# A change to a kernel

A Trainium2 kernel in raw Bass. Each change is traced through the code before it is run; then its result is given, and at the end why.

## The inputs

From the reference program:

~~~python
kernel_name = 'mk_cond_seq_d2_seqx_r4_830f2a'
~~~

The reference program's inputs, by name, type and shape:

~~~text
x: float32 [8, 512, 256]
cond_256: float32 [8, 64]
L0_cond_attn_gamma_w: float32 [256, 64]
L0_cond_attn_beta_w: float32 [256, 64]
L0_cond_W_q: float32 [256, 256]
L0_cond_W_k: float32 [256, 256]
L0_cond_W_v: float32 [256, 256]
L0_cond_W_o: float32 [256, 256]
L0_cond_attn_alpha_w: float32 [256, 64]
L0_cond_ffn_gamma_w: float32 [256, 64]
L0_cond_ffn_beta_w: float32 [256, 64]
L0_cond_gate_w: float32 [1024, 256]
L0_cond_hidden_w: float32 [1024, 256]
L0_cond_out_w: float32 [256, 1024]
L0_cond_out_b: float32 [256]
L0_cond_ffn_alpha_w: float32 [256, 64]
L1_cond_norm_w: float32 [256, 64]
L1_cond_up_w: float32 [2048, 256]
L1_cond_down_w: float32 [256, 1024]
~~~

## The kernel

This version passes the check below. Parts that the changes do not touch are left out, as marked.

~~~python
from contextlib import ExitStack
import concourse.bass as bass
from concourse import mybir
F32 = mybir.dt.float32
F32R = mybir.dt.float32r
F16 = mybir.dt.float16
BF16 = mybir.dt.bfloat16
ALU = mybir.AluOpType
ACT = mybir.ActivationFunctionType
AX_X = mybir.AxisListType.X
P = 128
EPS = 1e-6
QUANT_EPS = 1e-5
ROUND = 12582912.0
def build(nc, x, cond, w, out):
    B, S, D = x.shape
    C = cond.shape[1]
    F = w["gate_w"].shape[0]
    H = 16
    DH = D // H
    SCALE = (H / D) ** 0.5
    KD = D // P
    KF = F // P
    TT = S // P
    HT = P // DH
    NPART = 3
    KROWS = 6 * DH
    VW = 2 * DH
    Q_PARTS = (0, 1, 2, 0, 1, 0)
    K_PARTS = (0, 0, 0, 1, 1, 2)
# ... lines 31 to 33 left out
    T_SQ1, T_XN1, T_XT1, T_H1, T_HH1, T_HL1 = 1, 2, 3, 4, 5, 5
    T_QK, T_V = (7, 8, 10, 11), (12, 13)
    T_MAX = 18
    GROUP = 4
    T_TURN = [T_MAX + 2 * GROUP * (g + 1) for g in range(H // GROUP)]
# ... lines 39 to 53 left out
    NG = H // GROUP
# ... lines 55 to 58 left out
    W_TURN = {T_XT1: (0, 3), T_QK[1]: (3, 8), T_QK[2]: (8, 9)}
    W_HI = {T_HH1: (0, 3), T_QK[1] + 2: (3, 8), T_QK[3] + 1: (8, 9)}
    W_LO = {T_HH1: (0, 3), T_QK[1] + 2: (3, 8), T_QK[3] + 2: (8, 9)}
    for n in range(4):
        W_TURN[T_MAX + n] = W_HI[T_MAX + n] = W_LO[T_MAX + n] = (9 + n, 10 + n)
    with ExitStack() as ctx:
# ... lines 65 to 70 left out
        parts_d = nc.dram_tensor("parts_d", (B, 2, NPART, D, S), BF16).ap()
# ... lines 72 to 80 left out
        ident = sb("ident", [P, P], F32)
# ... lines 82 to 94 left out
        xa = sb("xa", [P, TT, D])
# ... lines 96 to 106 left out
        qk3 = sb("qk3", [P, 2, NPART, S], BF16)
        v3 = sb("v3", [P, TT, H, VW])
        stack_at = nc.sbuf_base
        qst = sb("qst", [P, H, S], BF16)
        kst = sb("kst", [P, H, S], BF16)
        vst = sb("vst", [P, TT, H, VW])
        negmax = sb("negmax", [P, H, TT])
        shift32 = sb("shift32", [GROUP * TT, P])
        shift3 = sb("shift3", [GROUP * TT, NPART, P], BF16)
        oraw = sb("oraw", [P, S])
        orec = sb("orec", [P, TT, GROUP])
# ... lines 118 to 148 left out
        h32_b = qk3[:, :, :, :].rearrange("p a n t -> p (a n t)")[:, 0:2 * KD * S].bitcast(F32).rearrange("p (k t) -> p k t", k=KD)
# ... lines 150 to 152 left out
        stage_q = qst[:, :, :].rearrange("p h t -> p (h t)").bitcast(F32)
        raw_qkv = stage_q[:, 0:3 * KD * D].rearrange("p (n i) -> p n i", i=D)
        raw_gh = p32_flat[:, 0:2 * KF * D].rearrange("p (n i) -> p n i", i=D)
        raw_out = p32_flat[:, 2 * KF * D:2 * KF * D + KD * F].rearrange("p (n i) -> p n i", i=F)
        core = ps("core", [P, 4, 512])
        smb = [core[:, n, :] for n in range(2)]
        stb = [core[:, 2 + n, :] for n in range(2)]
        core_flat = core[:, :, :].rearrange("p a b -> p (a b)")
        pvb = ps("pvb", [P, 512])
        gen = [ps(f"gen{i}", [P, 512]) for i in range(3)]
        xt_bank = gen[1][:, 0:KD * P]
        down_bank = gen[1][:, D:2 * D]
        qt_bank = pvb[:, :].bitcast(BF16)
        XT_BANK, QK_BANK, V_BANK, OT_BANK, OP_BANK = (2, 0), (0, 1, 1, 2), (0, 2), (0, 1), (1, 2)
        Y_BANK = 2
        wbank = gen + [pvb]
        first_bank = [smb[0], pvb, smb[1], stb[0], stb[1], smb[0], pvb, smb[1], stb[0], pvb, gen[1], gen[0], gen[2]]
        up_bank = smb + stb
        tern_bank = [smb[n].bitcast(BF16) for n in range(2)]
        def two_banks(b, pair):
            return (0, 2) if b == B - 1 else pair
        def gh_bank(b, n):
# ... lines 175 to 181 stand in the diff
        smax_mm smax shift_t shift_c shift_st shift_ld
        st_mm exp_ pv_mm o_raw o_tr o_rec o_norm
        o_t oh ol oproj xt_ x1_ x1b sq2 ms2 rs2 xn2 xt2 h32_2 hh2 hl2
        gh_mm tanh_ u_ a_ ah a_lo y_mm yt x2_ x2_st
        wsum wsum_mm wq_ tern tern_t_ tern_c up_t up_hi up_lo
        x2_ld0 x2_ld1 x2_ld2 x2_ld3 xr_ld0 xr_ld1 xr_ld2 xr_ld3 out_st0 out_st1 out_st2 out_st3
        sq3 ms3 rs3 xn3 xt3 h32_3 hh3 hl3 g_mm v2_mm gelu hmul amax qscale q32_ qi_ q_t q_tc d_mm final
        """.split()
        s = {n: sem(n) for n in names}
        def need(eng, name, per, b, k):
            v = b * per + k
            if isinstance(v, int) and (v <= 0 or b >= B):
                return
            eng.wait_ge(s[name], v)
        def ring(b, m):
            return (b * STEPS + m) % NP_BUF
        def past(eng, b):
            if not isinstance(b, int):
                eng.sem_inc(s["past"], 1)
        def run_pipeline(eng, iteration):
            for i in range(-1, B + 1):
                iteration(i, i >= 1, 0 <= i < B, i + 1 < B)
        def timeline(i, prev, here, prep):
            there = (prep, here, prev)
# ... lines 206 to 226 left out
                    (first_half, second_half)[half % 2](tile_at(FIRST_TILE + half // 2))
        def run_after(first_half, second_half):
            for step in range(FIRST_TILE + sum(HALVES) // 2, B * TT + L_DOWN):
                first_half(tile_at(step))
                second_half(tile_at(step))
        def groups(raw, rows, kchunks, dst):
            tiles = [(r, k) for k in range(kchunks) for r in range(rows)]
            return [([raw(r, k) for r, k in tiles[4 * g:4 * g + 4]],
                     [t[:, :, :].rearrange("p k n -> p (k n)")[:, 512 * g:512 * g + 512] for t in dst])
                    for g in range(len(tiles) // 4)]
        def cols(raw):
            return lambda r, k: raw[:, r, k * P:(k + 1) * P]
        WG_QKV = groups(cols(raw_qkv), 3 * KD, KD, wqkv)
        WG = (groups(cols(raw_o), KD, KD, wo)
              + groups(cols(raw_gh), 2 * KF, KD, wgh)
              + groups(cols(raw_out), KD, KF, wout))
        assert len(first_bank) == len(WG)
        WG_UP = groups(lambda r, k: raw_up[r // KF][:, r % KF, k * P:(k + 1) * P], 2 * KF, KD, wup)
        block = ctx.enter_context(nc.Block())
        def rows_of(t, b):
# ... lines 247 to 254 stand in the diff
                need(sp, name, per, b, k)
                past(sp, b)
# ... lines 257 to 263 stand in the diff
                sp.dma_start(raw_gh[:, KF * i:KF * i + KF, :], w[f"{n}_w"].rearrange("(r p) i -> p r i", p=P)).then_inc(s[f"raw_{n}_load"], 16)
            sp.dma_start(raw_out, w["out_w"].rearrange("(r p) i -> p r i", p=P)).then_inc(s["raw_out_load"], 16)
            for i, n in enumerate(KINDS[NFIRST:]):
                sp.dma_start(cw[:, NFIRST + i, :, :], w[n].rearrange("(k p) c -> p k c", p=P)).then_inc(s["cond2_load"], 16)
            sp.dma_start(obrow[:, :], w["out_b"].rearrange("(o d) -> o d", o=1).broadcast_to([B, D])).then_inc(s["ob_load"], 16)
            def stack(b, tile):
                for n in range(2):
                    need_sp(f"parts{n}_st", 16 * KD, b, 16 * (tile + 1))
                pieces = ((0, GROUP, "stack_first"), (GROUP, HT, "stack0_ld")) if tile == 0 else ((0, HT, "stack1_ld"),)
                for h0, h1, name in pieces:
                    need_sp("st_mm", 2 * STEPS, b - 1, 4 * (tile * HT + h1))
# ... lines 275 to 285 stand in the diff
                need_sp("pv_mm", NG * KT, b - 1, NG * KT // 2 * (tile + 1))
                h0 = tile * HT
                sp.dma_start(vst[:, :, h0:h0 + HT, :],
                             v_d[bass.ds(b, 1), :, :, h0:h0 + HT, :].rearrange("o p t h w -> p (o t) (h w)")).then_inc(s[f"v{tile}_ld"], 16)
            def shift(b, g):
                n0, n1 = g * GROUP * TT, (g + 1) * GROUP * TT
                need_sp("shift_c", 4 * NG, b, 4 * (g + 1))
                sp.dma_start(shift_d[bass.ds(b, 1), :, n0:n1, :].rearrange("o n m t -> m (o n) t"), shift3[:, :, :]).then_inc(s["shift_st"], 16)
                need_sp("shift_st", 16 * (H // GROUP), b, 16 * (g + 1))
                need_sp("st_mm", 2 * STEPS, b - 1, 4 * GROUP * (g + 1))
                sp.dma_start(qst[KROWS:KROWS + NPART, g * GROUP:(g + 1) * GROUP, :],
                             shift_d[bass.ds(b, 1), :, n0:n1, :].rearrange("o n (h j) t -> (o n) h (j t)", h=GROUP)).then_inc(s["shift_ld"], 16)
            def store_parts(b, j):
                need_sp("qk_l", 2 * KD, b, j + 1)
                sp.dma_start(parts_d[bass.ds(b, 1), j % 2, :, (j // 2) * P:(j // 2 + 1) * P, :].rearrange("o n p t -> p (o n) t"),
                             qk3[:, j % 2, :, :]).then_inc(s[f"parts{j % 2}_st"], 16)
            def load_xa(b):
                need_sp("sq1", TT, b, 0)
                need_sp("xn1", TT, b, 0)
                sp.dma_start(xa[:, :, :], rows_of(x, b)).then_inc(s["xa_load"], 16)
            def load_xr(b):
                need_sp("x1_", 2, b, 0)
                if b == 0:
                    sp.wait_ge(s["row_ob"], 1)
                sp.dma_start(xr[:, :, :], rows_of(x, b)).then_inc(s["xr_load"], 16)
            def store_x2(b):
                need_sp("x2_", 2, b, 2)
                sp.dma_start(rows_of(x2_d, b), x1[:, :, :]).then_inc(s["x2_st"], 16)
            def iteration(i, prev, here, prep):
                last, nxt = i - 1, i + 1
                if i == B - 1:
                    sp.wait_ge(s["v_mm"], TT // 2 * B)
                    sp.dma_start(raw_down.rearrange("p (r i) -> p r i", i=F), w["down_w"].rearrange("(r p) i -> p r i", p=P)).then_inc(s["raw_down_load"], 16)
                if not isinstance(i, int) or i >= 2:
                    store_x2(i - 2)
                if prev:
                    need_sp("yt", 2, last, 0)
                    need_sp("x1b", 1, last, 0)
                    if last == 0:
                        sp.wait_ge(s["alpha_stored"], 16)
                    sp.dma_start(al[:, :], alpha_d[bass.ds(last, 1), :].broadcast_to([P, 3 * D])).then_inc(s["al_load"], 16)
                if here:
                    v_load(i, 1)
                    shift(i, 1)
# ... lines 330 to 336 stand in the diff
                    first_stack()
                if here:
                    shift(i, 2)
                if prep:
                    if i != -1:
                        stack(nxt, 0)
                    store_parts(nxt, 2)
                    store_parts(nxt, 3)
                    need_sp("v_h", TT // 2, nxt, TT // 2)
                    sp.dma_start(v_d[bass.ds(nxt, 1), :, :, :, :].rearrange("o p t h w -> p (o t h w)"), v3[:, :, :, :]).then_inc(s["v_st"], 16)
                if here:
                    shift(i, 3)
                if prep and i != -1:
                    v_load(nxt, 0)
                if i == -1:
                    stack(0, 1)
                    sp.wait_ge(s["cw2_t"], 1)
                    sp.wait_ge(s["wt_t"], 1)
                    v_load(0, 0)
                if prep:
                    shift(nxt, 0)
                if i == -1:
                    sp.wait_ge(s["row_ob"], 1)
                    sp.dma_start(alpha_d, arow[:, :]).then_inc(s["alpha_stored"], 16)
                if here and prep:
# ... lines 362 to 375 left out
            def load_tile(b, t):
# ... lines 377 to 379 left out
                sp.dma_start(xa[:, t, :], tile_of(x2_d, b, t)).then_inc(s[f"x2_ld{t}"], 16)
            def tile_of(t, b, n):
                return t[bass.ds(b, 1), n * P:(n + 1) * P, :].rearrange("o p d -> p (o d)")
# ... lines 383 to 400 left out
        def _(pool):
            pool.memset(ident[:, :], 0.0).then_inc(s["ident_set"], 1)
            pool.memset(ident_bf[:, :], 0.0).then_inc(s["ident_set"], 1)
            pool.wait_ge(s["ident_set"], 2)
            for m in (ident, ident_bf):
                pool.affine_select(out=m[:, :], in_=m[:, :], compare_op=ALU.not_equal, fill=1.0, base=0,
                                   pattern=[[-1, P]], channel_multiplier=1).then_inc(s["ident_set"], 1)
            pool.memset(ones[:, :], 1.0).then_inc(s["consts_set"], 1)
            pool.memset(half_pow[:, :], -0.5).then_inc(s["consts_set"], 1)
            pool.memset(v3[:, :, :, DH:VW], 1.0).then_inc(s["consts_set"], 1)
            pool.wait_ge(s["consts_set"], 3)
            def rstd(b, i):
                need(pool, f"sq{i}", TT, b, TT)
                past(pool, b)
                st = stat[:, i % 2]
                pool.tensor_scalar(st[:, 1, :], st[:, 0, :], 1.0 / D, EPS, ALU.mult, ALU.add).then_inc(s[f"ms{i}"], 1)
                need(pool, f"ms{i}", 1, b, 1)
                pool.tensor_tensor(st[:, 2, :], st[:, 1, :], half_pow[:, :], ALU.pow).then_inc(s[f"rs{i}"], 1)
            def h_lo(b, i, h):
                for k in range(1 if (b, i) == (0, 1) else KD):
                    need(pool, f"hh{i}", KD, b, k + 1)
# ... lines 422 to 427 stand in the diff
                need(pool, "al_load", 16, b, 16)
                pool.tensor_tensor(x1[:, :, :], x1[:, :, :], al[:, 2 * D:3 * D].unsqueeze(1).broadcast_to([P, TT, D]), ALU.add).then_inc(s["x1b"], 1)
            def a_low(b, n):
                need(pool, "ah", NCH, b, n + 1)
                need(pool, "y_mm", NCH, b, n - 1)
                pool.tensor_tensor(a2[1][:, n % 2, :], a32[:, n % 2, :], a2[0][:, n % 2, :].bitcast(F32), ALU.subtract).then_inc(s["a_lo"], 1)
            def iteration(i, *there):
                at, stream = timeline(i, *there)
                for z in range(STEPS):
                    for b in at(z, T_SQ1):
                        rstd(b, 1)
                    for b in at(z, T_SQ2):
                        rstd(b, 2)
                    for n, t in enumerate(T_GH):
                        for b in at(z, t + 1):
                            if b != B - 1:
                                a_low(b, n)
                    for b in at(z, T_HL1):
                        h_lo(b, 1, hp)
                    for b in at(z, T_HL2):
                        h_lo(b, 2, hs)
                    for j, t in enumerate(T_QK):
                        for b in at(z, t + 2):
                            qk_parts(b, j)
                    if isinstance(i, int) and i == -1 and z == T_V[1] + 3:
                        pool.wait_ge(s["qk_l"], 2 * KD)
                        pool.memset(kst[KROWS:KROWS + NPART, :, :], 1.0).then_inc(s["kones"], 1)
                        pool.wait_ge(s["kones"], 1)
                    for b in at(z, T_BIAS):
                        bias(b)
                    for n, t in enumerate(T_GH):
# ... lines 459 to 473 left out
                if b == 0 and t == 0:
                    pool.wait_ge(s["up_t"], len(WG_UP))
                need(pool, "q32_", TT, b, t + 1)
                need(pool, "q_t", TT, b, t - 1)
                past(pool, b)
                pool.tensor_scalar(qi[t % 2], q32[t % 2], -ROUND, 1.0, ALU.add, ALU.mult).then_inc(s["qi_"], 1)
            def first_half(at):
                for b, t in at(L_SQ3):
                    rstd_b(b, t)
                for b, t in at(L_HH3):
                    h_lo_b(b, t)
            def second_half(at):
                for b, t in at(L_Q):
                    integers(b, t)
            run_pipeline(pool, iteration)
            run_after(first_half, second_half)
        @block.scalar
        def _(act):
            def split_hi(gs, t_sem, hi_sem, banks, g0=0, g1=None):
# ... lines 493 to 498 stand in the diff
                act.wait_ge(s["cw2_t"], 1)
                act.copy(x1_flat[0:C, 0:(NSC - NFIRST) * D], core_flat[0:C, 2 * S:2 * S + (NSC - NFIRST) * D]).then_inc(s["cw2_tc"], 1)
                act.copy(cwT_rows, pvb[0:C, :]).then_inc(s["cw2_tc"], 1)
            def squares(b, i, src):
                for t in range(TT):
                    act.activation(xn[:, t, :], src[:, t, :], ACT.Square, accum_out=stat[:, i % 2, 0, t:t + 1]).then_inc(s[f"sq{i}"], 1)
            def h_hi(b, i, h):
                for k in range(KD):
                    need(act, f"h32_{i}", KD, b, k + 1)
                    act.copy(h[0][:, k, :], h32[:, k, :]).then_inc(s[f"hh{i}"], 1)
            def exp(b, m):
                for k in range(2):
                    need(act, "st_mm", 2 * STEPS, b, 2 * m + k + 1)
                    if k == 0:
                        need(act, "pv_mm", NG * KT, b, (m - NP_BUF) // 2 + 1)
                    act.activation(p32[:, ring(b, m), k * S:(k + 1) * S], stb[k], ACT.Exp, scale=SCALE).then_inc(s["exp_"], 1)
            def o_out(b, g):
                need(act, "pv_mm", NG * KT, b, KT * (g + 1))
                need(act, "o_tr", NG, b, g)
                act.copy(oraw[:, :], pvb[:, :]).then_inc(s["o_raw"], 1)
            def tanh(b, n):
                need(act, "gh_mm", NCH, b, n + 1)
                if n == 0:
                    need(act, "qk_l", 2 * KD, b + 2, 2)
                need(act, "u_", NCH, b, n - 1)
                act.activation(th[:, n % 2, :], gh_bank(b, n)[:, 0:HALF], ACT.Tanh, scale=0.5).then_inc(s["tanh_"], 1)
            def a_high(b, n):
                need(act, "a_", NCH, b, n + 1)
                need(act, "y_mm", NCH, b, n - 1)
# ... lines 528 to 542 stand in the diff
                    need(act, "o_t", KD, b, k + 1)
                    act.copy(hs[0][:, k, :], gen[two_banks(b, OT_BANK)[k]][:, :]).then_inc(s["oh"], 1)
            def iteration(i, *there):
                at, stream = timeline(i, *there)
                for z in range(STEPS):
                    for b, m in stream(z, T_PV + 1):
                        if m % (2 * KT) == 2 * KT - 1:
                            o_out(b, m // (2 * KT))
# ... lines 551 to 559 stand in the diff
                    for n, t in enumerate(T_GH):
                        for b in at(z, t + 1):
                            if b != B - 1:
                                tanh(b, n)
                    for b, m in stream(z, T_ST):
                        exp(b, m)
                    for j, t in enumerate(T_QK):
                        for b in at(z, t + 2):
                            qk_middle(b, j)
                    for b in at(z, T_OT + 1):
                        o_high(b)
                    for b in at(z, T_SQ1):
                        need(act, "xa_load", 16, b, 16)
                        need(act, "qk_l", 2 * KD, b, 0)
# ... lines 574 to 585 stand in the diff
                        need(act, "x1_", 2, b, 2)
                        need(act, "xt1", KD, b + 2, KD)
                        squares(b, 2, x1)
                    for b in at(z, T_HH2):
                        h_hi(b, 2, hs)
                    for n, t in enumerate(T_GH):
                        for b in at(z, t + 1):
                            if b != B - 1:
                                a_high(b, n)
                    for n, t in enumerate(T_GH):
                        for b in at(z, t):
                            if b == B - 1:
                                tanh(b, n)
                                a_high(b, n)
                    for n in range(len(WG_UP) // 2):
                        if i * STEPS + z == (B - 1) * STEPS + Z_UP + n:
                            split_up(n)
                    run_between(i, z, first_half, second_half)
            def split_up(n):
                for g in (2 * n, 2 * n + 1):
                    act.wait_ge(s["up_t"], g + 1)
                    act.copy(WG_UP[g][1][0], up_bank[g % 4]).then_inc(s["up_hi"], 1)
            def first_half(at):
# ... lines 609 to 615 left out
                for b, t in at(L_SQ3):
# ... lines 617 to 620 left out
                    act.activation(xn_b[:, t, :], xa[:, t, :], ACT.Square, accum_out=stat[:, 1, 0, t:t + 1]).then_inc(s["sq3"], 1)
# ... lines 622 to 633 left out
        def _(dve):
# ... lines 635 to 638 left out
            dve.wait_ge(s["tab_mm"], 1)
            nt, nf = NSC * KD, NFIRST * KD
            dve.tensor_copy(table[:, 0:nf, :].rearrange("p n b -> p (n b)"), gen[1][:, 0:nf * B]).then_inc(s["tab_copy"], 1)
            def other_tables():
                dve.wait_ge(s["tab2_mm"], 1)
                dve.tensor_copy(table[:, nf:nt - KD, :].rearrange("p n b -> p (n b)"), gen[1][:, 0:(nt - KD - nf) * B]).then_inc(s["tab2_copy"], 1)
                dve.tensor_scalar(table[:, nt - KD:nt, :].rearrange("p n b -> p (n b)"), gen[1][:, (nt - KD - nf) * B:(nt - nf) * B], 1.0, None, ALU.add).then_inc(s["tab2_copy"], 1)
                dve.wait_ge(s["row_mm"], 1)
                dve.tensor_copy(arow[:, 0:2 * D], gen[0][0:B, :]).then_inc(s["row_copy"], 1)
                dve.wait_ge(s["row_copy"], 1)
                dve.wait_ge(s["ob_load"], 16)
                dve.tensor_tensor(arow[:, 2 * D:3 * D], arow[:, D:2 * D], obrow[:, :], ALU.mult).then_inc(s["row_ob"], 1)
            def split_lo(gs, hi_sem, lo_sem, banks, g0=0, g1=None):
                for g in range(g0, len(gs) if g1 is None else g1):
                    dst = gs[g][1]
                    dve.wait_ge(s[hi_sem], g + 1)
                    dve.tensor_tensor(dst[1], banks[g % len(banks)][:, :], dst[0].bitcast(F32), ALU.subtract).then_inc(s[lo_sem], 1)
            def xnorm(b, i, src):
                need(dve, f"rs{i}", 1, b, 1)
                for t in range(TT):
                    dve.tensor_scalar(xn[:, t, :], src[:, t, :], stat[:, i % 2, 2, t:t + 1], None, ALU.mult).then_inc(s[f"xn{i}"], 1)
            def affine(b, i, gamma, beta, c):
                for k in range(KD):
                    need(dve, f"xt{i}", KD, b, k + 1)
                    scale = cur[:, c, gamma * KD + k:gamma * KD + k + 1]
                    if beta is None:
# ... lines 665 to 676 left out
            def shift_parts(b, g):
                turned = smb[0][0:GROUP * TT, 0:P]
# ... lines 679 to 687 left out
            def heads_out(b, g):
# ... lines 689 to 691 left out
                dve.reciprocal(orec[:, :, :].unsqueeze(3), pv[:, :, :, DH:DH + 1]).then_inc(s["o_rec"], 1)
# ... lines 693 to 695 left out
                dve.tensor_tensor(o[:, :, g * GROUP * DH:(g + 1) * GROUP * DH].rearrange("p q (h d) -> p q h d", d=DH), pv[:, :, :, 0:DH],
                                  orec[:, :, :].unsqueeze(3).broadcast_to([P, TT, GROUP, DH]), ALU.mult).then_inc(s["o_norm"], 1)
            def qk_rest(b, j):
                need(dve, "qk_h", 2 * KD, b, j + 1)
                dve.tensor_tensor(rest[j], gen[QK_BANK[j]][:, :], qk3[:, j % 2, 0, :], ALU.subtract).then_inc(s["qk_r"], 1)
# ... lines 701 to 704 left out
            def first_residual(b, c):
                if c == 0:
# ... lines 707 to 709 left out
                    need(dve, "qk_l", 2 * KD, b + 1, 2 * KD)
# ... lines 711 to 729 left out
            def ternary_weights(step):
# ... lines 731 to 743 left out
                if step == 4:
                    dve.wait_ge(s["wq_"], 4)
                    dve.wait_ge(s["xt2"], KD * (B - 1))
                    dve.wait_ge(s["qk_l"], 2 * KD * B)
# ... lines 748 to 756 left out
            def iteration(i, *there):
                at, stream = timeline(i, *there)
                for z in range(STEPS):
                    for c in range(2):
                        for b in at(z, T_DOWN[KF * (c + 1) - 1] + 1):
                            second_residual(b, c)
                    for b, m in stream(z, T_PV + 2):
                        if m % (2 * KT) == 2 * KT - 1:
                            heads_out(b, m // (2 * KT))
                    for g, t in enumerate(T_TURN):
                        for b in at(z, t):
                            shift_parts(b, g)
                    for b, m in stream(z, T_MAX):
                        maxima(b, 2 * m)
                    for n, t in enumerate(T_GH):
                        for b in at(z, t + 1):
                            if b != B - 1:
                                swiglu(b, n)
                    for b, m in stream(z, T_MAX):
                        maxima(b, 2 * m + 1)
                    for b in at(z, T_XN1):
                        if i == -1:
                            dve.wait_ge(s["tab_copy"], 1)
# ... lines 780 to 797 stand in the diff
                    for b in at(z, T_XN2):
                        dve.tensor_copy(cur[:, 1, :].unsqueeze(2), table[:, :, bass.ds(b, 1)]).then_inc(s["cur2_set"], 1)
                        xnorm(b, 2, x1)
                    for b in at(z, T_H2):
                        need(dve, "cur2_set", 1, b, 1)
                        need(dve, "hl1", KD, b + 2, KD)
                        affine(b, 2, 2, 3, 1)
                    for b in at(z, T_OT + 1):
                        o_low(b)
                    for j, t in enumerate(T_QK):
                        for b in at(z, t + 1):
                            qk_rest(b, j)
                    if i == -1 and z in W_LO:
                        split_lo(WG, "wt_hi", "wt_lo", first_bank, *W_LO[z])
                    if i == -1 and z == Z_REST + 3:
                        other_tables()
                    if i == 0 and z == 0:
                        dve.wait_ge(s["tab2_copy"], 2)
                    if i == B - 1 and z in Z_TERN:
                        ternary_weights(Z_TERN.index(z))
                    for n, t in enumerate(T_GH):
# ... lines 819 to 825 left out
            def norm_b(b, t):
                if t == 0:
                    need(dve, "h32_3", KD * TT, b, 0)
                    dve.tensor_copy(cur[:, 0, :].unsqueeze(2), table[:, :, bass.ds(b, 1)]).then_inc(s["cur_set"], 1)
                need(dve, "rs3", TT, b, t + 1)
                dve.tensor_scalar(xn_b[:, t, :], xa[:, t, :], stat[:, 1, 2, t:t + 1], None, ALU.mult).then_inc(s["xn3"], 1)
            def scale_b(b, t):
                if b == 0 and t == 0:
                    for n in range(2):
                        dve.wait_ge(s[f"parts{n}_st"], 16 * KD * B)
# ... lines 836 to 877 left out
                for b, t in at(L_QT):
                    q_copy(b, t)
                for b, t in at(L_H3):
                    scale_b(b, t)
                for b, t in at(0):
                    quantise(b, t)
            run_pipeline(dve, iteration)
            run_after(first_half, second_half)
        @block.tensor
        def _(pe):
            def exact(out_, terms, start=True, stop=True, **kw):
                passes = [(l[a], r[c]) for l, r in terms for a, c in ((0, 0), (0, 1), (1, 0))]
                for i, (l, r) in enumerate(passes):
                    last = pe.matmul(out_, l, r, start=start and i == 0, stop=stop and i == len(passes) - 1, **kw)
                return last
            pe.wait_ge(s["ident_set"], 4)
            pe.wait_ge(s["cond_load"], 16 * (1 + NFIRST))
            pe.transpose(gen[0][0:C, 0:B], condr[:, :], ident[0:B, 0:B]).then_inc(s["cond_t"], 1)
            for i in range(NFIRST):
# ... lines 897 to 902 stand in the diff
                for k in range(KD):
# ... lines 904 to 916 stand in the diff
                    pe.wait_ge(s["cond2_load"], 16 * (len(KINDS) - NFIRST))
                    pe.wait_ge(s["wt_lo"], len(WG))
                    for i in range(len(KINDS) - NFIRST):
                        for k in range(KD):
                            n = i * KD + k
                            to, n = (rest_t, n) if i < NSC - NFIRST else (rows_t, n - (NSC - NFIRST) * KD)
                            last = pe.transpose(to[:, n * P:(n + 1) * P], cw[:, NFIRST + i, k, :], ident[:, :])
                    last.then_inc(s["cw2_t"], 1)
                else:
                    pe.wait_ge(s["cw2_tc"], 2)
                    for i in range(NSC - NFIRST):
                        for k in range(KD):
                            n = i * KD + k
                            last = pe.matmul(gen[1][:, n * B:(n + 1) * B], cwT_rest[:, i, k * P:(k + 1) * P], condT[:, :], start=True, stop=True)
                    last.then_inc(s["tab2_mm"], 1)
                    pe.matmul(gen[0][0:B, :], condT[:, :], cwT_rows, start=True, stop=True).then_inc(s["row_mm"], 1)
            def other_weights(g0, g1):
                for g in range(g0, g1):
                    if g == 0:
# ... lines 936 to 945 left out
                    if bank in qkv_bank and bank not in first_bank[0:g]:
                        pe.wait_ge(s["qkv_lo"], qkv_bank.index(bank) + 1)
                    if bank in first_bank[0:g]:
                        pe.wait_ge(s["wt_lo"], g - first_bank[0:g][::-1].index(bank))
                    for i, a in enumerate(WG[g][0]):
                        last = pe.transpose(bank[:, i * P:(i + 1) * P], a, ident[:, :])
                    last.then_inc(s["wt_t"], 1)
            def norm_t(b, i):
                need(pe, f"xn{i}", TT, b, TT)
                for k in range(KD):
                    for t in range(TT):
                        last = pe.transpose(gen[XT_BANK[k]][:, t * P:(t + 1) * P], xn[:, t, k * P:(k + 1) * P], ident[:, :])
# ... lines 958 to 960 left out
            def scores_max(b, n):
                for first, name in ((0, "stack_first"), (TT * GROUP, "stack0_ld"), (TT * HT, "stack1_ld")):
# ... lines 963 to 968 left out
                pe.matmul(smb[n % 2], qst[0:KROWS, h, q * P:(q + 1) * P], kst[0:KROWS, h, :], start=True, stop=True).then_inc(s["smax_mm"], 1)
            def shift_turn(b, g):
                need(pe, "smax", 2 * STEPS, b, TT * GROUP * (g + 1))
                pe.transpose(smb[0][0:GROUP * TT, 0:P], negmax[:, g * GROUP:(g + 1) * GROUP, :].rearrange("p h t -> p (h t)"), ident[:, :]).then_inc(s["shift_t"], 1)
            def scores(b, m):
# ... lines 974 to 976 left out
                for k in range(2):
                    h = GROUP * g + 2 * pair + k
                    need(pe, "exp_", 2 * STEPS, b, 2 * m + k - 1)
                    last = pe.matmul(stb[k], kst[0:KROWS + NPART, h, kt * P:(kt + 1) * P], qst[0:KROWS + NPART, h, :], start=True, stop=True)
                    last.then_inc(s["st_mm"], 1)
            def weighted(b, m):
# ... lines 983 to 988 left out
                for j in range(GROUP):
                    last = pe.matmul(pvb[j * VW:(j + 1) * VW, :], vst[:, kt, GROUP * g + j, :],
                                     p32[:, ring(b, m - 1 + j // 2), (j % 2) * S:(j % 2 + 1) * S], start=(kt == 0), stop=(kt == KT - 1))
                last.then_inc(s["pv_mm"], 1)
            def turn_group(b, g):
                need(pe, "o_raw", NG, b, g + 1)
                for q in range(TT):
                    last = pe.transpose(pvb[:, q * P:(q + 1) * P], oraw[:, q * P:(q + 1) * P], ident[:, :])
                last.then_inc(s["o_tr"], 1)
            def project_qk(b, j):
                if j == 0:
                    need(pe, "hl1", KD, b, KD)
                    if b == 0:
                        pe.wait_ge(s["qkv_lo"], len(WG_QKV))
# ... lines 1003 to 1014 left out
            def turn_o(b):
# ... lines 1016 to 1018 left out
                for k in range(KD):
                    for t in range(TT):
                        last = pe.transpose(gen[two_banks(b, OT_BANK)[k]][:, t * P:(t + 1) * P], o[:, t, k * P:(k + 1) * P], ident[:, :])
# ... lines 1022 to 1070 left out
            def turn_up(n):
# ... lines 1072 to 1075 left out
                for g in (2 * n, 2 * n + 1):
                    if g >= 4:
                        pe.wait_ge(s["up_lo"], g - 3)
                    for c, a in enumerate(WG_UP[g][0]):
                        last = pe.transpose(up_bank[g % 4][:, c * P:(c + 1) * P], a, ident[:, :])
                    last.then_inc(s["up_t"], 1)
            def iteration(i, *there):
                at, stream = timeline(i, *there)
                for z in range(STEPS):
                    turned = [(b, g) for g, t in enumerate(T_TURN) for b in at(z, t)]
                    for b, g in turned:
                        shift_turn(b, g)
                    if not turned:
                        for b, m in stream(z, T_MAX):
                            scores_max(b, 2 * m)
                    for b, m in stream(z, T_ST):
                        if isinstance(b, int) and b == 0 and m == 0:
                            pe.wait_ge(s["kones"], 1)
                        scores(b, m)
                    for b, m in stream(z, T_PV):
                        if m % 4 == 3:
                            weighted(b, m - 2)
                            weighted(b, m)
                    for b, g in turned:
                        need(pe, "shift_c", 4 * NG, b, 4 * g + 2)
                        for b2, m in stream(z, T_MAX):
                            scores_max(b2, 2 * m)
                    for b, m in stream(z, T_MAX):
# ... lines 1104 to 1112 stand in the diff
                        need(pe, "v_h", TT // 2, b, 0)
# ... lines 1114 to 1119 stand in the diff
                    for j, t in enumerate(T_QK):
                        for b in at(z, t):
                            project_qk(b, j)
                    for b in at(z, T_XT2):
                        need(pe, "qk_r", 2 * KD, b + 2, 1)
                        norm_t(b, 2)
                    for j, t in enumerate(T_V):
                        for b in at(z, t):
                            project_v(b, j)
                    if i == -1 and z in W_TURN:
                        other_weights(*W_TURN[z])
                    if i == -1 and z in (Z_REST, Z_REST + 2):
                        other_tables((z - Z_REST) // 2)
                    for n, t in enumerate(T_GH):
                        for b in at(z, t):
                            gate_hidden(b, n)
                    for n, t in enumerate(T_DOWN):
                        for b in at(z, t):
                            swiglu_down(b, n)
                    for b, m in stream(z, T_PV + 1):
# ... lines 1140 to 1147 left out
            def norm_t_b(b, t):
# ... lines 1149 to 1151 left out
                for k in range(KD):
                    last = pe.transpose(xt_bank[:, k * P:(k + 1) * P], xn_b[:, t, k * P:(k + 1) * P], ident[:, :])
# ... lines 1154 to 1210 left out
~~~

## The check

Each version is built for the chip and then run in the instruction-level simulator with its race detector on. The run must end, and the outputs must be finite and agree with the reference within bounds. A version can fail by a data race, a semaphore race, a deadlock, NaN or inf, wrong values, a read of memory that it has not written, or a refusal by the build. The simulator fills memory that was never written with NaN and refuses most reads of bytes that still belong to an earlier tile.

## Change 1, to the kernel above

~~~diff
--- before.py
+++ after.py
@@ -175,7 +175,7 @@
             return gen[0] if b == B - 1 else gen[n % 2]
         qkv_bank = [smb[1], stb[0], stb[1]]
         names = """past raw_gate_load raw_hidden_load raw_out_load raw_up_load raw_down_load raw_qkv_load raw_o_load cond_load cond2_load ob_load ident_set consts_set cond_t cond_tc cw_t cw_tc cw2_t cw2_tc
-        tab_mm tab_copy tab2_mm tab2_copy stack_first qkv_t qkv_hi qkv_lo row_mm row_copy row_ob alpha_stored kones
+        tab_mm tab_copy tab2_mm tab2_copy stack_first first_qh first_qm first_kh first_km qkv_t qkv_hi qkv_lo row_mm row_copy row_ob alpha_stored kones
         wt_t wt_hi wt_lo cur_set cur2_set
         xa_load xr_load al_load sq1 ms1 rs1 xn1 xt1 h32_1 hh1 hl1
         qk_mm qk_h qk_r qk_m qk_l v_mm v_h parts0_st parts1_st v_st stack0_ld stack1_ld v0_ld v1_ld
@@ -247,8 +247,16 @@
             return t[bass.ds(b, 1), :, :].rearrange("o (t p) d -> p (o t) d", p=P)
         def stack_part(eng, st, which, parts, b, tile, h0, h1, name):
             for g, part in enumerate(parts):
-                eng.dma_start(st[g * DH:(g + 1) * DH, tile * HT + h0:tile * HT + h1, :],
-                              parts_d[bass.ds(b, 1), which, part, tile * P + h0 * DH:tile * P + h1 * DH, :].rearrange("o (h d) t -> d (o h) t", d=DH)).then_inc(s[name], 16)
+                stack_rows(eng, st, which, g, part, b, tile, h0, h1, name)
+        def stack_rows(eng, st, which, g, part, b, tile, h0, h1, name):
+            eng.dma_start(st[g * DH:(g + 1) * DH, tile * HT + h0:tile * HT + h1, :],
+                          parts_d[bass.ds(b, 1), which, part, tile * P + h0 * DH:tile * P + h1 * DH, :].rearrange("o (h d) t -> d (o h) t", d=DH)).then_inc(s[name], 16)
+        def first_part(eng, which, part, name):
+            eng.dma_start(parts_d[0, which, part, 0:P, :], qk3[:, which, part, :]).then_inc(s[name], 16)
+        def first_rows(eng, st, which, parts, part):
+            for g, p in enumerate(parts):
+                if p == part:
+                    stack_rows(eng, st, which, g, part, 0, 0, 0, GROUP, "stack_first")
         @block.sync
         def _(sp):
             def need_sp(name, per, b, k):
@@ -257,7 +265,6 @@
             sp.dma_start(condr[:, :], cond).then_inc(s["cond_load"], 16)
             for i, n in enumerate(KINDS[:NFIRST]):
                 sp.dma_start(cw[:, i, :, :], w[n].rearrange("(k p) c -> p k c", p=P)).then_inc(s["cond_load"], 16)
-            sp.dma_start(xa[:, :, :], rows_of(x, 0)).then_inc(s["xa_load"], 16)
             sp.wait_ge(s["xa_load"], 16)
             sp.dma_start(raw_o, w["W_o"].rearrange("(r p) i -> p r i", p=P)).then_inc(s["raw_o_load"], 16)
             for i, n in enumerate(("gate", "hidden")):
@@ -275,11 +282,26 @@
                     for st, which, parts in ((qst, 0, Q_PARTS), (kst, 1, K_PARTS)):
                         stack_part(sp, st, which, parts, b, tile, h0, h1, name)
             def first_stack():
+                sp.wait_ge(s["qk_h"], 1)
+                first_part(sp, 0, 0, "first_qh")
+                sp.wait_ge(s["qk_m"], 1)
+                first_part(sp, 0, 1, "first_qm")
                 sp.wait_ge(s["qkv_t"], len(WG_QKV))
+                sp.wait_ge(s["first_qh"], 16)
+                first_rows(sp, qst, 0, Q_PARTS, 0)
+                sp.wait_ge(s["qk_l"], 1)
+                first_part(sp, 0, 2, "parts0_st")
+                sp.wait_ge(s["qk_l"], 2)
+                first_part(sp, 1, 2, "parts1_st")
+                sp.wait_ge(s["first_qm"], 16)
+                first_rows(sp, qst, 0, Q_PARTS, 1)
                 sp.wait_ge(s["parts0_st"], 16)
-                stack_part(sp, qst, 0, Q_PARTS, 0, 0, 0, GROUP, "stack_first")
+                first_rows(sp, qst, 0, Q_PARTS, 2)
+                sp.wait_ge(s["parts1_st"], 16)
+                first_rows(sp, kst, 1, K_PARTS, 2)
                 stack_part(sp, qst, 0, Q_PARTS, 0, 0, GROUP, HT, "stack0_ld")
-                sp.wait_ge(s["parts1_st"], 16)
+                for name in ("first_kh", "first_km"):
+                    sp.wait_ge(s[name], 16)
                 stack_part(sp, kst, 1, K_PARTS, 0, 0, GROUP, HT, "stack0_ld")
             def v_load(b, tile):
                 need_sp("v_st", 16, b, 16)
@@ -330,7 +352,7 @@
                     load_xr(i)
                 if i + 2 < B:
                     load_xa(i + 2)
-                if prep:
+                if prep and i != -1:
                     store_parts(nxt, 0)
                     store_parts(nxt, 1)
                 if i == -1:
@@ -422,6 +444,8 @@
                     pool.tensor_tensor(h[1][:, k, :], h32[:, k, :], h[0][:, k, :].bitcast(F32), ALU.subtract).then_inc(s[f"hl{i}"], 1)
             def qk_parts(b, j):
                 need(pool, "qk_m", 2 * KD, b, j + 1)
+                if b == 0 and j >= 2:
+                    pool.wait_ge(s[f"parts{j % 2}_st"], 16)
                 pool.tensor_tensor(qk3[:, j % 2, 2, :], rest[j], qk3[:, j % 2, 1, :], ALU.subtract).then_inc(s["qk_l"], 1)
             def bias(b):
                 need(pool, "xn2", TT, b, TT)
@@ -493,6 +517,7 @@
                 for g in range(g0, len(gs) if g1 is None else g1):
                     act.wait_ge(s[t_sem], g + 1)
                     act.copy(gs[g][1][0], banks[g % len(banks)][:, :]).then_inc(s[hi_sem], 1)
+            act.dma_start(xa[:, :, :], rows_of(x, 0)).then_inc(s["xa_load"], 16)
             for i, n in enumerate(("W_q", "W_k", "W_v")):
                 act.dma_start(raw_qkv[:, KD * i:KD * i + KD, :], w[n].rearrange("(r p) i -> p r i", p=P)).then_inc(s["raw_qkv_load"], 16)
             def other_tables():
@@ -528,15 +553,27 @@
                 act.copy(a2[0][:, n % 2, :], a32[:, n % 2, :]).then_inc(s["ah"], 1)
             def qk_high(b, j):
                 need(act, "qk_mm", 2 * KD, b, j + 1)
-                need(act, f"parts{j % 2}_st", 16 * KD, b, 16 * (j // 2))
+                if b == 0 and j >= 2:
+                    act.wait_ge(s[("first_qh", "first_kh")[j % 2]], 16)
+                else:
+                    need(act, f"parts{j % 2}_st", 16 * KD, b, 16 * (j // 2))
                 act.copy(qk3[:, j % 2, 0, :], gen[QK_BANK[j]][:, :]).then_inc(s["qk_h"], 1)
+                if (b, j) == (0, 1):
+                    act.wait_ge(s["qk_h"], 2)
+                    first_part(act, 1, 0, "first_kh")
             def v_high(b, j):
                 need(act, "v_mm", TT // 2, b, j + 1)
                 need(act, "v_st", 16, b, 0)
                 act.copy(v3[:, 2 * j:2 * j + 2, :, 0:DH], gen[V_BANK[j]][:, :].rearrange("p (t h d) -> p t h d", t=2, h=H)).then_inc(s["v_h"], 1)
             def qk_middle(b, j):
                 need(act, "qk_r", 2 * KD, b, j + 1)
+                if b == 0 and j >= 2:
+                    act.wait_ge(s[("first_qm", "first_km")[j % 2]], 16)
+                    act.wait_ge(s["qk_l"], j - 1)
                 act.copy(qk3[:, j % 2, 1, :], rest[j]).then_inc(s["qk_m"], 1)
+                if (b, j) == (0, 1):
+                    act.wait_ge(s["qk_m"], 2)
+                    first_part(act, 1, 1, "first_km")
             def o_high(b):
                 need(act, "gh_mm", NCH, b, 0)
                 for k in range(KD):
@@ -551,9 +588,6 @@
                     for j, t in enumerate(T_QK):
                         for b in at(z, t + 1):
                             qk_high(b, j)
-                            if b == 0 and j == 3:
-                                act.wait_ge(s["parts1_st"], 16)
-                                stack_part(act, kst, 1, K_PARTS, 0, 0, 0, GROUP, "stack_first")
                     for j, t in enumerate(T_V):
                         for b in at(z, t + 1):
                             v_high(b, j)
@@ -574,12 +608,19 @@
                         need(act, "xt2", KD, b - 3, KD)
                         squares(b, 1, xa)
                     if i == -1 and z == T_XN1:
-                        split_hi(WG_QKV, "qkv_t", "qkv_hi", qkv_bank)
+                        split_hi(WG_QKV, "qkv_t", "qkv_hi", qkv_bank, 0, 1)
                     for b in at(z, T_HH1):
                         need(act, "v_mm", TT // 2, b, 0)
                         h_hi(b, 1, hp)
+                        if b == 0:
+                            split_hi(WG_QKV, "qkv_t", "qkv_hi", qkv_bank, 1, 3)
                     if i == -1 and z in W_HI:
                         split_hi(WG, "wt_t", "wt_hi", first_bank, *W_HI[z])
+                    if i == -1 and z == T_QK[1] + 2:
+                        act.wait_ge(s["first_kh"], 16)
+                        first_rows(act, kst, 1, K_PARTS, 0)
+                        act.wait_ge(s["first_km"], 16)
+                        first_rows(act, kst, 1, K_PARTS, 1)
                     if i == -1 and z == Z_REST + 1:
                         other_tables()
                     for b in at(z, T_SQ2):
@@ -780,18 +821,16 @@
                             dve.tensor_copy(cur[:, 0, 0:nf].unsqueeze(2), table[:, 0:nf, bass.ds(b, 1)]).then_inc(s["cur_set"], 1)
                         else:
                             dve.tensor_copy(cur[:, 0, :].unsqueeze(2), table[:, :, bass.ds(b, 1)]).then_inc(s["cur_set"], 1)
+                        xnorm(b, 1, xa)
                         if i == -1:
                             split_lo(WG_QKV, "qkv_hi", "qkv_lo", qkv_bank, 0, 1)
-                        xnorm(b, 1, xa)
-                        if i == -1:
-                            split_lo(WG_QKV, "qkv_hi", "qkv_lo", qkv_bank, 1, 2)
                     for b in at(z, T_H1):
                         need(dve, "cur_set", 1, b, 1)
                         affine(b, 1, 0, 1, 0)
                         if i == -1:
-                            split_lo(WG_QKV, "qkv_hi", "qkv_lo", qkv_bank, 2, 3)
                             dve.wait_ge(s["hh1"], KD)
                             dve.tensor_tensor(hp[1][:, 1, :], h32[:, 1, :], hp[0][:, 1, :].bitcast(F32), ALU.subtract).then_inc(s["hl1"], 1)
+                            split_lo(WG_QKV, "qkv_hi", "qkv_lo", qkv_bank, 1, 3)
                     for c in range(2):
                         for b in at(z, T_OP[c] + 1):
                             first_residual(b, c)
@@ -897,6 +936,15 @@
                 for k in range(KD):
                     last = pe.transpose(core_flat[0:C, (i * KD + k) * P:(i * KD + k + 1) * P], cw[:, i, k, :], ident[:, :])
             last.then_inc(s["cw_t"], 1)
+            def transpose_weights(gs, t_sem, lo_sem, banks, g0=0, g1=None):
+                for g in range(g0, len(gs) if g1 is None else g1):
+                    if g >= len(banks):
+                        pe.wait_ge(s[lo_sem], g + 1 - len(banks))
+                    for i, a in enumerate(gs[g][0]):
+                        last = pe.transpose(banks[g % len(banks)][:, i * P:(i + 1) * P], a, ident[:, :])
+                    last.then_inc(s[t_sem], 1)
+            pe.wait_ge(s["raw_qkv_load"], 16 * 3)
+            transpose_weights(WG_QKV, "qkv_t", "qkv_lo", qkv_bank, 0, 1)
             pe.wait_ge(s["cond_tc"], 1)
             pe.wait_ge(s["cw_tc"], 1)
             for i in range(NFIRST):
@@ -904,13 +952,6 @@
                     n = i * KD + k
                     last = pe.matmul(gen[1][:, n * B:(n + 1) * B], cwT_first[:, i, k * P:(k + 1) * P], condT[:, :], start=True, stop=True)
             last.then_inc(s["tab_mm"], 1)
-            def transpose_weights(gs, t_sem, lo_sem, banks, g0=0, g1=None):
-                for g in range(g0, len(gs) if g1 is None else g1):
-                    if g >= len(banks):
-                        pe.wait_ge(s[lo_sem], g + 1 - len(banks))
-                    for i, a in enumerate(gs[g][0]):
-                        last = pe.transpose(banks[g % len(banks)][:, i * P:(i + 1) * P], a, ident[:, :])
-                    last.then_inc(s[t_sem], 1)
             def other_tables(step):
                 rest_t, rows_t = core_flat[0:C, 2 * S:4 * S], pvb[0:C, :]
                 if step == 0:
@@ -1104,9 +1145,6 @@
                         scores_max(b, 2 * m + 1)
                     for b in at(z, T_OT):
                         turn_o(b)
-                    if i == -1 and z == T_XN1:
-                        pe.wait_ge(s["raw_qkv_load"], 16 * 3)
-                        transpose_weights(WG_QKV, "qkv_t", "qkv_lo", qkv_bank)
                     if i == 0 and z == 0:
                         pe.wait_ge(s["wt_lo"], len(WG))
                     for b in at(z, T_XT1):
@@ -1114,6 +1152,8 @@
                         need(pe, "yt", 2, b - 3, 2)
                         need(pe, "ol", KD, b - 2, 1)
                         norm_t(b, 1)
+                        if b == 0:
+                            transpose_weights(WG_QKV, "qkv_t", "qkv_lo", qkv_bank, 1, 3)
                     for c in range(2):
                         for b in at(z, T_OP[c]):
                             project_o(b, c)
~~~

### Trace

1. Hunks in order.
- Names: four new semaphores, `first_qh`, `first_qm`, `first_kh`, `first_km`.
- Helpers: `stack_part` split into `stack_rows`; new `first_part` (qk3 to parts_d) and `first_rows` (parts_d to qst/kst).
- The xa load for batch 0 leaves SP and becomes ACT's first DMA.
- `first_stack` stores and stacks piece by piece; `store_parts(nxt, 0/1)` is skipped at i = -1.
- Pool `qk_parts` gains a wait for j >= 2.
- ACT `qk_high` and `qk_middle` change waits for b = 0 and issue the k stores; the act `stack_part` goes, and `first_rows` for kst appears at z == T_QK[1]+2.
- QKV weight turning: group 0 goes early on PE, groups 1 and 2 after `norm_t(0,1)`; ACT `split_hi` and DVE `split_lo` are reordered to match.

2. Shapes. `pvb[j * VW:(j + 1) * VW]` for four j fills 128 partitions, so VW = 32, DH = 16, D = 256, KD = 2, HT = 8, KROWS = 96, TT = 4, S = 512, and WG_QKV has 12 tiles in 3 groups. `first_part` moves `qk3[:, which, part, :]`, [128, 512] BF16, to `parts_d[0, which, part, 0:P, :]`, also [128, 512]. It is a plain DMA with no cast, so SP and ACT may issue it.

3. Does `stack_first` still reach its old total? Before: six DMAs for qst plus six for kst, 192. Now `Q_PARTS = (0, 1, 2, 0, 1, 0)` gives 3 + 2 + 1 = 6 on SP. `K_PARTS = (0, 0, 0, 1, 1, 2)` gives 3 + 2 on ACT and 1 on SP. Total 12, 192 again. `stack0_ld` keeps 6 + 6. `parts0_st` gets 16 from `first_part(sp, 0, 2, "parts0_st")` and 16 from `store_parts(0, 2)`, 32 = 16 * KD; `parts1_st` likewise.

4. Are the parts_d reads ordered after their writes? Part 0 for q waits `first_qh`, part 1 `first_qm`, part 2 `parts0_st`, each at 16. For k, ACT waits `first_kh` and `first_km`; SP's part 2 waits `parts1_st`. The `stack0_ld` reads of all q parts follow all three q waits on SP. Those of k follow the loop over `first_kh, first_km` after `parts1_st`. By the Trainium skill on DMA, the full 16 means that all data landed, and each of these semaphores carries one DMA at that count.

5. Are qk3 sources ready when the stores start? `first_qh` waits `qk_h` 1, `first_qm` waits `qk_m` 1, part 2 waits `qk_l` 1 and 2. ACT's k stores are preceded by `act.wait_ge(s["qk_h"], 2)` and `act.wait_ge(s["qk_m"], 2)`, so the copies have completed rather than merely been issued.

6. Can the j = 2 or j = 3 writes overtake readers of j = 0 or 1? The old wait on `parts0_st` implied everything behind `qk_l`; the new ones are narrower.
- `qk_high(0,2)` at z = 11 overwrites `qk3[:, 0, 0, :]`. Readers: the `first_qh` store, waited for, and DVE `qk_rest(0,0)`. `qk_middle(0,0)` stands on ACT at z = 9 with a wait for `qk_r` 1, before z = 11.
- j = 3 at z = 12: `qk_middle(0,1)` at z = 10 waited for `qk_r` 2, and `first_kh` covers the store.
- `qk_middle(0,2)` overwrites part 1: the store is covered by `first_qm`, Pool's read by `act.wait_ge(s["qk_l"], j - 1)` = 1. For j = 3 it is 2, and `first_km`.
- `qk_parts(0,2)` overwrites part 2: `parts0_st` at 16. The second increment cannot come earlier, since `store_parts(0,2)` needs `qk_l` 3.
These close.

7. What of `rest[j]`? The old `qk_h` 3 implied that Pool had read `rest[0]`; the new one implies only that ACT has passed `qk_middle(0,0)`'s wait. If `rest[2]` shared bytes with `rest[0]`, DVE could overwrite too soon. The definition of `rest` is left out; the index is j, not j % 2, unlike qk3, which suggests four separate views. This stays a residual risk.

8. Is the early qst write safe over `raw_qkv`, which lies in `stage_q`? `sp.wait_ge(s["qkv_t"], len(WG_QKV))` precedes the first qst row, and `qkv_t` is carried by each group's last transpose. For kst, `first_kh` stands behind `qk_h` 2, hence behind `qk_mm` 2 and `qkv_lo` 3. The kst memset rows are 96 to 98, disjoint from rows 0 to 95.

9. PSUM banks. Group 0 goes to `qkv_bank[0]`, smb[1], core bank 1, while DVE may still be copying the cond transposes from `core_flat[0:C, ...]`. Those take NFIRST * 256 columns. NFIRST is left out; norm 1 uses table rows 0 and 1 and norm 2 rows 2 and 3, so 2 is the natural value: 512 columns, bank 0 only. PE and DVE then touch different banks, which the Trainium skill's PSUM page allows. Groups 1 and 2 use core banks 2 and 3, whose other use, `rest_t`, waits for `wt_lo` of all WG. `other_weights` takes smb[1] at g = 2 only after `qkv_lo` 1.

10. Deadlock walk. PE waits `raw_qkv_load` 48, all issued at ACT's start without conditions. It turns group 0, then waits `cond_tc` and `cw_tc`, which DVE gives in its preamble without needing `qkv_t`. At z = 2, ACT `split_hi(0,1)` needs only `qkv_t` 1; DVE does `xnorm` then `split_lo(0,1)`. At z = 3, PE `norm_t` needs `xn1`, then turns groups 1 and 2, whose banks are fresh (`g >= len(banks)` never holds).

At z = 4, DVE `affine` needs `xt1`, then waits `hh1` 2; ACT at z = 5 runs `h_hi` from `h32_1` first, then `split_hi(1,3)`. DVE's `split_lo(1,3)` follows `hl1`, and its waits are fed by ACT. PE's `other_weights(0,3)` at z = 3 needs `qkv_lo` 1, already coming. `project_qk(0,0)` at z = 7 needs `qkv_lo` 3. No cycle.

11. SP and the new waits. `first_stack` needs `qk_h`, `qk_m` at 1 and `qk_l` at 2; the last comes from Pool j = 1, which has no new wait. Pool j = 2 waits for SP's store, issued before SP waits on any later value. ACT at z = 10 waits for its own two DMAs, already issued at z = 9 and z = 10. `load_xa(1)` ahead needs only `sq1` and `xn1` 4. Closed.

12. xa. ACT issues the load ahead of the raw loads; `squares(0,1)` waits `xa_load` 16, DVE reads after `rs1`, and SP's own `wait_ge(s["xa_load"], 16)` is still fed. The next load waits `sq1` and `xn1` at 4, after that first 16 was consumed.

13. The names in the printed list come to under 200 semaphores, against the 256 on the core, of which some are reserved. `(b, j) == (0, 1)` has the form already used in `h_lo`.

14. Weighing. No printed line shows a certain fault. The riskiest new access is `qk_high(0,2)` overwriting `qk3[:, 0, 0, :]` after only `first_qh`; it is closed by `need(act, "qk_r", 2 * KD, b, j + 1)` in `qk_middle(0,0)`, earlier on ACT. What remains is unseen aliasing of `rest` or a larger NFIRST, either of which would be a data race. The forecast is a pass.

Verdict before the run: it passes the check (chance of passing: 82 in 100).

### Result

The version passed the check. It also gave the right result on a Trainium2 chip.

## Why change 1 passed

A near version failed with a data race:

~~~text
RaceCondition: Single-core race (core 0)
WRITE(qk3) without proper synchronization with prior op READ(qk3) which is Pool instruction #16, but this WRITE is only synchronized with Pool instructions through #15.
Prior Instruction I-1002 :  PL TensorTensor wait:S[qk_m]>=1 out=[dt.bfloat16@qk3_set+1024:[[3072, 128], [1, 512]]] in=[dt.float32@th_set:[[512, 128], [1, 512]], dt.bfloat16@qk3_set+512:[[3072, 128], [1, 512]]] op=AluOpType.subtract  update:S[qk_l]++1
Current Instruction I-1947 : ACT TensorCopy wait:S[first_qm]>=16 out=[dt.bfloat16@qk3_set+512:[[3072, 128], [1, 512]]] in=[dt.float32@xn_set:[[1024, 128], [1, 512]]]  update:S[qk_m]++1
~~~

From that version to this one:

~~~diff
--- before.py
+++ after.py
@@ -570,4 +570,5 @@
                 if b == 0 and j >= 2:
                     act.wait_ge(s[("first_qm", "first_km")[j % 2]], 16)
+                    act.wait_ge(s["qk_l"], j - 1)
                 act.copy(qk3[:, j % 2, 1, :], rest[j]).then_inc(s["qk_m"], 1)
                 if (b, j) == (0, 1):
~~~

The easiest place to break was `qk_middle(0,2)` on ACT. Its `act.copy(qk3[:, j % 2, 1, :], rest[j])` overwrites part 1 of q, which Pool's `qk_parts(0,0)` reads as an operand. Before change 1, `qk_high(0,2)`, earlier on ACT, waited `parts0_st` at 16. That store followed `qk_l` 1, so Pool's read was over. The change replaces that wait with `first_qh`, and `first_qm` guards part 1.

`first_qm` follows a store that waits only for `qk_m` 1. It proves the DMA has read part 1, not that Pool has. The added `act.wait_ge(s["qk_l"], j - 1)` restores the order: 1 for j = 2, 2 for j = 3.

The near version lacks exactly that line. Its message names Pool I-1002, reading `qk3_set+512` and incrementing `qk_l`, and ACT I-1947, writing `qk3_set+512` under `wait:S[first_qm]>=16`. ACT is ordered only through Pool instruction #15, while the read is #16.

The rule comes from the message and the code: an overwrite by a compute engine needs a wait or an explicit drain that implies every reader's completion, DMA and engine alike. The j = 3 pair was not named by the message.

The trace in hindsight. The forecast was right. Step 6 decided it: "Pool's read by `act.wait_ge(s["qk_l"], j - 1)` = 1" is the very line the near version lacks. Step 14 names `qk_high(0,2)` as riskiest; the run shows the break at `qk_middle(0,2)`.

Step 9 is false in "whose other use, `rest_t`": `first_bank` also holds `stb[0]` at g = 3 and 8 and `stb[1]` at g = 4, the first uses gated by `qkv_lo` 2 and 3.

Step 7 rested on the left-out `rest`. The message settles one pair: `rest[0]` lies in `th_set`, `rest[2]` in `xn_set`. Step 9 guessed NFIRST; the pass shows no conflict, not its value. Step 2 inferred VW; row steps 3072 and 1024 agree with S = 512 and D = 256.

To carry over. When one late store's semaphore is split into an earlier one per part, list each part's other engine readers. A wait for the part's store covers the DMA's read and what was waited for before the store was issued, so any compute reader that the store did not wait for needs a wait or an explicit drain that implies its completion before the overwrite.
